# A change to a kernel

A Trainium2 kernel in Tile for eight cores. Each change is traced through the code before it is run; then its result is given, and at the end why.

## The inputs

From the reference program:

~~~python
kernel_name = 'mk_decoder_preln_d1_seqx_r8_d85b9a'
~~~

The reference program's inputs, by name, type and shape, before any split over the cores:

~~~text
x: bfloat16 [16, 56, 128]
ctx_1024: bfloat16 [16, 1500, 128]
fside_BxS2_0: bfloat16 [16, 1500]
L0_attn_qkv_w: bfloat16 [384, 128]
L0_attn_qkv_b: bfloat16 [384]
L0_attn_proj_w: bfloat16 [128, 128]
L0_attn_proj_b: bfloat16 [128]
L0_xattn_Wq: bfloat16 [128, 128]
L0_xattn_Wk: bfloat16 [128, 128]
L0_xattn_Wv: bfloat16 [128, 128]
L0_xattn_Wo: bfloat16 [128, 128]
L0_ffn_Wg: bfloat16 [128, 32]
L0_ffn_W1: bfloat16 [32, 128, 64]
L0_ffn_W2: bfloat16 [32, 64, 128]
L0_ffn_W3: bfloat16 [32, 128, 64]
L0_ffn_Ws1: bfloat16 [128, 128]
L0_ffn_Ws2: bfloat16 [128, 128]
L0_ffn_Ws3: bfloat16 [128, 128]
~~~

## The kernel

This version passes the check below.

~~~python
import math
from concourse import mybir
import concourse.bass as bass
F32 = mybir.dt.float32
BF = mybir.dt.bfloat16
I32 = mybir.dt.int32
ACT = mybir.ActivationFunctionType
ALU = mybir.AluOpType
AX = mybir.AxisListType
NB, S, D, H, HD = 2, 56, 128, 16, 8
SK, KC, NCH = 1500, 125, 12
NE, HE, NP = 32, 64, 17
T = NB * S
SCALE = 1.0 / math.sqrt(HD)
EPS = 1e-5
CAP = 448
LN_MAX = 27.0
BIAS_MAX = 40.0
def input_shard_spec():
    ax = ("core_a", "core_b", "hbm")
    return {
        "x": (ax, None, None),
        "ctx_1024": (ax, None, None),
        "fside_BxS2_0": (ax, None),
    }
def slow_path(tc, ins, out, t, ps_sc, ps_ms, ps_acc):
    nc = tc.nc
    ident, wT2, KT = t["ident"], t["wT2"], t["KT"]
    HB = HD * 2
    v = nc.vector
    with tc.sbuf_pool(name="slow", bufs=1) as sp, tc.sbuf_pool(name="slow2", bufs=2) as rp:
        S2 = sp.tile([T, S], BF, name="S2")
        v.tensor_tensor(S2[:], ident[0:T, 0:S], ident[0:T, S:T], ALU.add)
        rowI = sp.tile([T, HB], I32, name="rowI")
        nc.gpsimd.iota(rowI[:], pattern=[[0, HB]], base=0, channel_multiplier=1)
        colI = sp.tile([T, HB], I32, name="colI")
        nc.gpsimd.iota(colI[:], pattern=[[1, HB]], base=0, channel_multiplier=0)
        pm = sp.tile([T, HB], F32, name="pairm")
        cm = sp.tile([T, HB], F32, name="colm")
        v.tensor_scalar(pm[:], rowI[:], float(S), None, ALU.is_ge)
        v.tensor_scalar(cm[:], colI[:], float(HD), None, ALU.is_ge)
        v.tensor_tensor(pm[:], pm[:], cm[:], ALU.is_equal)
        def softmax_rows(src, scale, p):
            mxr = rp.tile([T, 1], F32, name="mxr")
            v.tensor_reduce(mxr[:], src, axis=AX.X, op=ALU.max)
            v.tensor_scalar(mxr[:], mxr[:], -scale, None, ALU.mult)
            smr = rp.tile([T, 1], F32, name="smr")
            nc.scalar.activation(p, src, ACT.Exp, bias=mxr[:], scale=scale, accum_out=smr[:])
            v.reciprocal(smr[:], smr[:])
            return smr
        def pick(dst, U, rinv):
            v.scalar_tensor_tensor(dst, U, rinv[:, 0:1], pm[:], ALU.mult, ALU.mult)
        def heads_to_OT(OT, b, ZZ):
            o = ps_acc()
            nc.tensor.matmul(o[:, 0:S], lhsT=ZZ[:], rhs=S2[:], start=True, stop=True)
            v.tensor_copy(OT[:, bass.ds(b * S, S)], o[:, 0:S])
        def normed_T(xs, tag):
            st6 = sp.tile([T, 6], F32, name="st6" + tag)
            mv2 = sp.tile([T, 2], F32, name="mv2" + tag)
            v.bn_stats(st6[:], xs[:])
            v.bn_aggr(mv2[:], st6[:])
            rs = sp.tile([T, 1], F32, name="rsl" + tag)
            nc.scalar.activation(rs[:], mv2[:, 1:2], ACT.Ln, bias=t["epsT"][0:T])
            nc.scalar.activation(rs[:], rs[:], ACT.Exp, scale=-0.5)
            xb = sp.tile([T, D], BF, name="xb" + tag)
            v.tensor_scalar(xb[:], xs[:], mv2[:, 0:1], rs[:, 0:1], ALU.subtract, ALU.mult)
            xbP = ps_ms()
            nc.tensor.matmul(xbP[:, 0:T], lhsT=xb[:], rhs=ident[0:T, 0:T], start=True, stop=True)
            xbT = sp.tile([128, T], BF, name="xbT" + tag)
            v.tensor_copy(xbT[:], xbP[:, 0:T])
            return xbT
        def all_heads(name, qb):
            qf = sp.tile([128, NB, H, S], BF, name=name)
            nc.gpsimd.memset(qf[:], 0.0)
            for r in range(2):
                v.tensor_copy(qf[64 * r:64 * r + 64, :, 8 * r:8 * r + 8], qb[64 * r:64 * r + 64])
            return qf[:].rearrange("p b h s -> p (b h s)")
        OT1 = sp.tile([128, T], BF, name="OT1")
        qf1 = all_heads("qf1", t["qbd1"][:])
        vz = sp.tile([S, NB, D], BF, name="vz")
        for b in range(NB):
            v.tensor_copy(vz[:, b], t["vS"][64 * b:64 * b + S])
        vz = vz[:].rearrange("p b d -> p (b d)")
        ZZ = sp.tile([T, D], BF, name="ZZ")
        with tc.For_i(0, NB, 1) as b:
            with tc.For_i(0, 8, 1) as G:
                s = ps_ms()
                nc.tensor.matmul(s[0:T, 0:S], lhsT=qf1[:, bass.ds(b * (8 * T) + G * T, T)], rhs=t["kT"][:, bass.ds(b * 64, S)],
                                 start=True, stop=True)
                p = rp.tile([T, S], BF, name="pself")
                rinv = softmax_rows(s[0:T, 0:S], SCALE, p[:])
                tp = ps_acc()
                nc.tensor.matmul(tp[0:S, 0:T], lhsT=p[:], rhs=ident[0:T, 0:T], start=True, stop=True)
                pT = rp.tile([S, T], BF, name="pTself")
                v.tensor_copy(pT[:], tp[0:S, 0:T])
                u = ps_ms()
                nc.tensor.matmul(u[0:T, 0:D], lhsT=pT[:], rhs=vz[:, bass.ds(b * D, D)], start=True, stop=True)
                pick(ZZ[:, bass.ds(G * HB, HB)], u[0:T, bass.ds(G * HB, HB)], rinv)
            heads_to_OT(OT1, b, ZZ)
        a = ps_acc()
        nc.tensor.matmul(a[0:T, 0:D], lhsT=OT1[:], rhs=t["tS0"][:, 0:128], start=True, stop=False)
        nc.tensor.matmul(a[0:T, 0:D], lhsT=t["ones1"][:], rhs=t["brow"][:, 0:128], start=False, stop=True)
        x1N = sp.tile([T, D], F32, name="x1N")
        v.tensor_tensor(x1N[:], a[0:T, 0:D], t["xN"][:], ALU.add)
        x1b = normed_T(x1N, "a")
        q2s = ps_ms()
        nc.tensor.matmul(q2s[:, 0:T], lhsT=wT2[:, 2], rhs=x1b[:], start=True, stop=True)
        q2T = sp.tile([128, T], BF, name="q2T")
        v.tensor_copy(q2T[:], q2s[:, 0:T])
        qb = sp.tile([128, NB, 8, S], BF, name="qbs")
        t["blockdiag"](qb, q2T)
        OT2 = sp.tile([128, T], BF, name="OT2")
        V2 = sp.tile([KC, NCH, D], BF, name="V2")
        bb = sp.tile([T, SK], BF, name="bb")
        qf2 = all_heads("qf2", qb[:])
        ctxf = t["ctxT"][:].rearrange("p b k -> p (b k)")
        KTf = KT[:].rearrange("p b k -> p (b k)")
        with tc.For_i(0, NB, 1) as b:
            nc.sync.dma_start(out=bb[:], in_=ins["fside_BxS2_0"][bass.ds(b, 1), :].to_broadcast([T, SK]))
            with tc.For_i(0, NCH, 1) as c:
                vp = ps_acc()
                nc.tensor.matmul(vp[0:KC, 0:D], lhsT=ctxf[:, bass.ds(b * 1508 + c * KC, KC)], rhs=wT2[:, 1],
                                 start=True, stop=True)
                v.tensor_copy(V2[:].rearrange("p c d -> p (c d)")[:, bass.ds(c * D, D)], vp[0:KC, 0:D])
            with tc.For_i(0, 8, 1) as G:
                ss = rp.tile([T, SK], F32, name="sfull")
                for q in range(3):
                    s = ps_ms()
                    nc.tensor.matmul(s[0:T, 0:500], lhsT=qf2[:, bass.ds(b * (8 * T) + G * T, T)],
                                     rhs=KTf[:, bass.ds(b * SK + 500 * q, 500)], start=True, stop=True)
                    v.scalar_tensor_tensor(ss[:, 500 * q:500 * q + 500], s[0:T, 0:500], SCALE, bb[:, 500 * q:500 * q + 500], ALU.mult, ALU.add)
                p = rp.tile([T, SK], BF, name="pcross")
                rinv = softmax_rows(ss[:], 1.0, p[:])
                pT = rp.tile([KC, NCH, T], BF, name="pTcross")
                for q in range(3):
                    tp = ps_acc()
                    for j in range(4):
                        c = 4 * q + j
                        nc.tensor.matmul(tp[0:KC, j * T:(j + 1) * T], lhsT=p[:, c * KC:(c + 1) * KC], rhs=ident[0:T, 0:T],
                                         start=True, stop=True)
                    v.tensor_copy(pT[:, 4 * q:4 * q + 4], tp[0:KC, 0:4 * T].rearrange("p (j n) -> p j n", j=4))
                u = ps_ms()
                for c in range(NCH):
                    nc.tensor.matmul(u[0:T, 0:D], lhsT=pT[:, c], rhs=V2[:, c], start=c == 0, stop=c == NCH - 1)
                pick(ZZ[:, bass.ds(G * HB, HB)], u[0:T, bass.ds(G * HB, HB)], rinv)
            heads_to_OT(OT2, b, ZZ)
        a2 = ps_acc()
        nc.tensor.matmul(a2[0:T, 0:D], lhsT=OT2[:], rhs=t["tS4"][:, 0:128], start=True, stop=True)
        x2N = sp.tile([T, D], F32, name="x2N")
        v.tensor_tensor(x2N[:], a2[0:T, 0:D], x1N[:], ALU.add)
        x2b = normed_T(x2N, "b")
        Ls = ps_ms()
        nc.tensor.matmul(Ls[0:T, 0:NE], lhsT=x2b[:], rhs=t["wgN"][:], start=True, stop=True)
        pr = sp.tile([T, NE], F32, name="pr")
        rinv = softmax_rows(Ls[0:T, 0:NE], 1.0, pr[:])
        v.tensor_scalar(pr[:], pr[:], rinv[:, 0:1], None, ALU.mult)
        efI = sp.tile([T, NE, NE], I32, name="efI")
        nc.gpsimd.iota(efI[:], pattern=[[1, NE], [-1, NE]], base=0, channel_multiplier=0)
        tie = sp.tile([T, NE, NE], F32, name="tie")
        gt = sp.tile([T, NE, NE], F32, name="gt")
        eq = sp.tile([T, NE, NE], F32, name="eq")
        own = pr[:].unsqueeze(2).to_broadcast([T, NE, NE])
        oth = pr[:].unsqueeze(1).to_broadcast([T, NE, NE])
        v.tensor_scalar(tie[:], efI[:], 0.0, None, ALU.is_gt)
        v.tensor_tensor(gt[:], oth, own, ALU.is_gt)
        v.tensor_tensor(eq[:], oth, own, ALU.is_equal)
        v.tensor_tensor(eq[:], eq[:], tie[:], ALU.mult)
        v.tensor_tensor(gt[:], gt[:], eq[:], ALU.add)
        rank = sp.tile([T, NE], F32, name="rank")
        v.tensor_reduce(rank[:], gt[:], axis=AX.X, op=ALU.add)
        sl = sp.tile([T, NE], BF, name="sl")
        v.tensor_scalar(sl[:], rank[:], 3.5, None, ALU.is_lt)
        cP = ps_acc()
        nc.tensor.matmul(cP[0:1, 0:NE], lhsT=t["onesC"][0:T], rhs=sl[:], start=True, stop=True)
        cnt = sp.tile([1, NE], BF, name="cnt")
        v.tensor_copy(cnt[:], cP[0:1, 0:NE])
        cnts = sp.tile([1, 8, NE], BF, name="cnts")
        with tc.collective(replica_groups=[list(range(8))], shared_outs=[cnts[:]], sems=1) as cc:
            (rv,) = cc.sems
            cc.remote_dma_broadcast_einops(cnts[:], cnt[:], remote_sem=rv, repeat="R p f -> S p R f")
            cc.wait_inc(rv, 16, acquire=[cnts[:]])
        lowI = sp.tile([1, 8, 8], I32, name="lowI")
        nc.gpsimd.iota(lowI[:], pattern=[[1, 8], [-1, 8]], base=0, channel_multiplier=0)
        low = sp.tile([1, 64], F32, name="low")
        v.tensor_scalar(low[:], lowI[:].rearrange("p a b -> p (a b)"), 0.0, None, ALU.is_gt)
        pid = nc.vector.partition_id()
        mine = sp.tile([1, 8], F32, name="mine")
        v.tensor_copy(mine[:], low[:, bass.ds(pid * 8, 8)])
        before = sp.tile([1, 8, NE], BF, name="before")
        v.tensor_tensor(before[:], cnts[:], mine[:].unsqueeze(2).to_broadcast([1, 8, NE]), ALU.mult)
        tri = sp.tile([T, T], BF, name="tri")
        v.tensor_scalar(tri[:], t["idI"][0:T, 0:T], 0.0, None, ALU.is_gt)
        pos = ps_ms()
        nc.tensor.matmul(pos[0:T, 0:NE], lhsT=tri[:], rhs=sl[:], start=True, stop=False)
        for r in range(8):
            nc.tensor.matmul(pos[0:T, 0:NE], lhsT=t["ones1"][:], rhs=before[:, r], start=False, stop=r == 7)
        keep = sp.tile([T, NE], F32, name="keep")
        v.tensor_scalar(keep[:], pos[0:T, 0:NE], CAP - 0.5, None, ALU.is_lt)
        v.tensor_tensor(keep[:], keep[:], sl[:], ALU.mult)
        wk = sp.tile([T, 2 + NE], BF, name="wk")
        nc.gpsimd.memset(wk[:, 0:2], 1.0)
        v.tensor_tensor(wk[:, 2:], keep[:], pr[:], ALU.mult)
        w2f = t["w2"][:].rearrange("p n d -> p (n d)")
        with tc.For_i(0, NP, 1) as p:
            hb = ps_sc()
            nc.tensor.matmul(hb[:, 0, 0:T], lhsT=t["w1"][:, bass.ds(p * 128, 128)], rhs=x2b[:], start=True, stop=True)
            nc.tensor.matmul(hb[:, 1, 0:T], lhsT=t["w3"][:, bass.ds(p * 128, 128)], rhs=x2b[:], start=True, stop=True)
            sg = rp.tile([128, T], F32, name="sgl")
            nc.scalar.activation(sg[:], hb[:, 0, 0:T], ACT.Silu)
            gl = rp.tile([128, T], BF, name="gl")
            wx = rp.tile([T, 2, HE], BF, name="wx")
            v.tensor_copy(wx[:], wk[:, bass.ds(p * 2, 2)].unsqueeze(2).to_broadcast([T, 2, HE]))
            v.tensor_tensor(sg[:], sg[:], hb[:, 1, 0:T], ALU.mult)
            wb = ps_ms()
            nc.tensor.matmul(wb[:, 0:T], lhsT=wx[:].rearrange("p a h -> p (a h)"), rhs=ident[0:T, 0:T], start=True, stop=True)
            v.tensor_tensor(gl[:], sg[:], wb[:, 0:T], ALU.mult)
            y = ps_acc()
            nc.tensor.matmul(y[0:T, 0:D], lhsT=gl[:], rhs=w2f[:, bass.ds(p * D, D)], start=True, stop=True)
            v.tensor_tensor(x2N[:], x2N[:], y[0:T, 0:D], ALU.add)
        yS = sp.tile([T, D], BF, name="yS")
        v.tensor_copy(yS[:], x2N[:])
        evS = sp.tile([T, 8, D], BF, name="evS")
        with tc.collective(replica_groups=[list(range(8))], shared_outs=[evS[:]], sems=1) as cc:
            (rv,) = cc.sems
            cc.remote_dma_broadcast_einops(evS[:], yS[:], remote_sem=rv, repeat="R p f -> S p R f")
            cc.wait_inc(rv, 16, acquire=[evS[:]])
        nc.sync.dma_start(out=out[:, :, :].rearrange("(r b) s d -> (b s) r d", b=NB), in_=evS[:])
def kernel(tc, ins, outs):
    nc = tc.nc
    out = outs[0]
    ET = mybir.EngineType
    with (
        tc.sbuf_pool(name="const", bufs=1) as cp,
        tc.sbuf_pool(name="work", bufs=1) as wp,
        tc.sbuf_pool(name="rot", bufs=4) as rp,
        tc.psum_pool(name="ps", bufs=2) as pp,
    ):
      with tc.manual_schedule(engines={ET.Activation, ET.PE, ET.DVE, ET.Pool, ET.SP}):
        def ps_sc():
            return pp.tile([128, 2, 512], F32, name="sc", tag="sc")
        def ps_ms():
            return pp.tile([128, 512], F32, name="ms", tag="ms")
        def ps_acc():
            return pp.tile([128, 512], F32, name="acc", tag="acc")
        xN = cp.tile([T, D], BF, name="xN")
        nc.sync.dma_start(out=xN[:], in_=ins["x"][:, :, :].rearrange("b s d -> (b s) d"))
        qkvN = cp.tile([128, 3, D], BF, name="qkvN")
        nc.scalar.dma_start(out=qkvN[:], in_=ins["L0_attn_qkv_w"][:, :].rearrange("(c e) d -> e c d", c=3))
        nc.scalar.preload_act_table_set("natural_log_exp_and_others")
        wN = cp.tile([128, 5, D], BF, name="wN")
        nc.sync.dma_start(out=wN[:, 0], in_=ins["L0_attn_proj_w"][:, :])
        nc.sync.dma_start(out=wN[:, 1], in_=ins["L0_xattn_Wk"][:, :])
        ctxT = cp.tile([128, NB, 1504], BF, name="ctxT")
        cf = ins["ctx_1024"][:, :, :].rearrange("b s d -> (b s) d")
        nc.sync.dma_start_transpose(ctxT[:, 0].unsqueeze(1), cf[0:1504])
        ctxTb = [ctxT[:, 0, 0:SK], ctxT[:, 1, 4:4 + SK]]
        qkvb = cp.tile([128, 3], BF, name="qkvb")
        nc.scalar.dma_start(out=wN[:, 2], in_=ins["L0_xattn_Wv"][:, :])
        biasR = cp.tile([NB * NCH, KC], BF, name="biasR")
        nc.scalar.dma_start(out=biasR[:], in_=ins["fside_BxS2_0"][:, :].rearrange("b (c p) -> (b c) p", p=KC))
        nc.sync.dma_start(out=wN[:, 3], in_=ins["L0_xattn_Wq"][:, :])
        nc.sync.dma_start_transpose(ctxT[:, 1].unsqueeze(1), cf[1496:3000])
        pbc = cp.tile([128, 1], BF, name="pbc")
        nc.sync.dma_start(out=wN[:, 4], in_=ins["L0_xattn_Wo"][:, :])
        wgN = cp.tile([128, NE], BF, name="wgN")
        w1 = cp.tile([128, NP * 128], BF, name="w1")
        w3 = cp.tile([128, NP * 128], BF, name="w3")
        w2 = cp.tile([128, NP, D], BF, name="w2")
        for wt, n, ns in ((w1, "L0_ffn_W1", "L0_ffn_Ws1"), (w3, "L0_ffn_W3", "L0_ffn_Ws3")):
            nc.sync.dma_start(out=wt[:, 0:128], in_=ins[ns][:, :])
            nc.sync.dma_start(out=wt[:, 128:].rearrange("d (e h) -> d e h", h=HE),
                              in_=ins[n][:, :, :].rearrange("e d h -> d e h"))
        nc.sync.dma_start(out=w2[:, 1:], in_=ins["L0_ffn_W2"][:, :, :].rearrange("(p a) h d -> (a h) p d", a=2))
        idI = cp.tile([128, 128], I32, name="idI")
        nc.gpsimd.iota(idI[:], pattern=[[1, 128]], base=0, channel_multiplier=-1)
        hI = cp.tile([128, 8], I32, name="hI")
        for r in range(2):
            nc.gpsimd.iota(hI[64 * r:64 * r + 64], pattern=[[-8, 8]], base=0, channel_multiplier=1)
        nc.gpsimd.dma_start(out=qkvb[:], in_=ins["L0_attn_qkv_b"][:].rearrange("(c p) -> p c", c=3))
        nc.gpsimd.dma_start(out=pbc[:], in_=ins["L0_attn_proj_b"][:].rearrange("(p o) -> p o", o=1))
        onesC = cp.tile([128, 1], BF, name="onesC")
        nc.gpsimd.memset(onesC[:], 1.0)
        fl = wp.tile([128, 5], F32, name="fl")
        nc.gpsimd.memset(fl[:], 0.0)
        lim = cp.tile([128, 5], F32, name="lim")
        nc.gpsimd.memset(lim[:, 0:2], LN_MAX)
        nc.gpsimd.memset(lim[:, 2:4], math.exp(LN_MAX))
        nc.gpsimd.memset(lim[:, 4:5], BIAS_MAX)
        st = wp.tile([1, 64], BF, name="stats")
        nc.gpsimd.memset(st[:], 0.0)
        nc.gpsimd.dma_start(out=wgN[:], in_=ins["L0_ffn_Wg"][:, :])
        nc.gpsimd.dma_start(out=w2[:, 0], in_=ins["L0_ffn_Ws2"][:, :])
        wz = cp.tile([128, 512], BF, name="wz")
        nc.vector.memset(wz[:], 0.0)
        def warm(ps, n):
            for _ in range(n):
                nc.tensor.matmul(ps, lhsT=wz[:, 0:128], rhs=wz[:, 0:ps.shape[-1]], start=True, stop=True, skip_group_check=True)
        wp0 = ps_acc()[:]
        warm(wp0, 6)
        epsT = cp.tile([128, 1], F32, name="epsT")
        nc.vector.memset(epsT[:], EPS)
        denM = cp.tile([128, 32], BF, name="denM")
        nc.vector.memset(denM[:], 1.0)
        msk = cp.tile([128, 1], F32, name="msk")
        ones1 = cp.tile([1, T], BF, name="ones1")
        nc.vector.memset(ones1[:], 1.0)
        epsM = cp.tile([128, 128], BF, name="epsM")
        em, ee = math.frexp(EPS / 64)
        eps_hi = math.ldexp(round(em * 256) / 256, ee)
        nc.gpsimd.memset(epsM[0:64], eps_hi)
        nc.gpsimd.memset(epsM[64:128], EPS / 64 - eps_hi)
        onesA = cp.tile([128, T], BF, name="onesA")
        nc.gpsimd.memset(onesA[:], 1.0)
        onesD = cp.tile([128, 128], BF, name="onesD")
        nc.vector.memset(onesD[:], 1.0 / D)
        xnT = wp.tile([128, NB, 64], BF, name="xnT")
        nc.vector.memset(xnT[:], 0.0)
        IC = cp.tile([128, 256], BF, name="IC")
        ident = IC[:, 0:128]
        nc.vector.tensor_scalar(ident, idI[:], 0.0, None, ALU.is_equal)
        nc.vector.tensor_scalar(IC[:, 128:256], ident, 1.0 / D, None, ALU.subtract)
        m8a = cp.tile([128, 8], F32, name="m8a")
        nc.vector.tensor_scalar(m8a[:], hI[:], 0.0, None, ALU.is_ge)
        nc.vector.tensor_scalar(msk[:], hI[:, 0:1], 56.0, None, ALU.is_lt)
        bst = wp.tile([T, 6], F32, name="bst")
        mv = wp.tile([T, 2], F32, name="mv")
        nc.vector.bn_stats(bst[:], xN[:])
        nc.vector.bn_aggr(mv[:], bst[:])
        rs1 = wp.tile([T, 1], F32, name="rs1")
        xcN = wp.tile([T, D], BF, name="xcN")
        nc.vector.tensor_scalar(xcN[:], xN[:], mv[:, 0:1], None, ALU.subtract)
        nc.scalar.activation(rs1[:], mv[:, 1:2], ACT.Ln, bias=epsT[0:T])
        nc.scalar.activation(rs1[:], rs1[:], ACT.Exp, scale=-0.5)
        m8 = cp.tile([128, 8], F32, name="m8")
        nc.vector.scalar_tensor_tensor(m8[:], hI[:], 7.0, m8a[:], ALU.is_le, ALU.mult)
        m8x = cp.tile([128, 8, S], BF, name="m8x")
        dg = wp.tile([T, T], BF, name="dg")
        nc.vector.tensor_scalar(dg[:], ident[0:T, 0:T], rs1[:, 0:1], None, ALU.mult)
        nc.vector.tensor_copy(m8x[:], m8[:].unsqueeze(2).to_broadcast([128, 8, S]))
        wT = cp.tile([128, 3, D], BF, name="wT")
        wT2 = cp.tile([128, 3, D], BF, name="wT2")
        wtP = ps_sc()
        for i in range(3):
            nc.tensor.matmul(wtP[:, 0, i * 128:(i + 1) * 128], lhsT=qkvN[:, i], rhs=ident, start=True, stop=True)
        nc.scalar.copy(wT[:].rearrange("p c d -> p (c d)"), wtP[:, 0, 0:384])
        xnP = ps_ms()
        nc.tensor.matmul(xnP[:, 0:T], lhsT=xcN[:], rhs=dg[:], start=True, stop=True)
        warm(wp0[:, 0:256], 1)
        nc.vector.tensor_copy(xnT[:, :, 0:S], xnP[:, 0:T].rearrange("p (b s) -> p b s", b=NB))
        m4 = cp.tile([128, 4], F32, name="m4")
        nc.vector.tensor_tensor(m4[:], m8[:, 0:4], m8[:, 4:8], ALU.add)
        nc.vector.tensor_scalar(denM[:], denM[:], msk[:, 0:1], None, ALU.mult)
        PM = cp.tile([128, 4, 256], BF, name="PM")
        OM = cp.tile([128, 4, 256], BF, name="OM")
        def mm(o, lhsT, rhs, cols):
            m = lhsT.shape[-1]
            for g in range(0, m if cols else 1, 32):
                e = min(m, g + 32) if cols else m
                nc.tensor.matmul(o[g:e], lhsT=lhsT[:, g:e], rhs=rhs, start=True, stop=True, skip_group_check=True,
                                 **({"tile_position": (0, g)} if cols else {}))
        def masked_w(dst, wi, tP, cols=False, cpy=nc.vector.tensor_copy):
            mm(tP[:, 0:256], wN[:, wi], IC[:], cols)
            tS = wp.tile([128, 256], BF, name="tS%d" % wi)
            cpy(tS[:], tP[:, 0:256])
            for h in range(4):
                nc.gpsimd.tensor_scalar(dst[:, h], tS[:], m4[:, h:h + 1], 1.0, ALU.mult, ALU.mult)
            return tS
        tS0 = masked_w(PM, 0, ps_acc(), cpy=nc.scalar.copy)
        qP = ps_sc()
        qQ = ps_ms()
        xf = xnT[:].rearrange("p b s -> p (b s)")
        nc.tensor.matmul(qQ[:, 0:128], lhsT=wT[:, 0], rhs=xf, start=True, stop=True)
        nc.tensor.matmul(qP[:, 1, 0:128], lhsT=wT[:, 1], rhs=xf, start=True, stop=True)
        nc.tensor.matmul(qP[:, 1, 256:384], lhsT=xf, rhs=wT[:, 2], start=True, stop=True)
        nc.tensor.matmul(xnP[0:KC, 128:128 + NB * NCH], lhsT=biasR[:], rhs=ident[0:NB * NCH, 0:NB * NCH], start=True, stop=True)
        warm(wp0[:, 0:256], 1)
        qT = wp.tile([128, T], BF, name="qT")
        kT = wp.tile([128, 128], BF, name="kT")
        vS = wp.tile([128, D], BF, name="vS")
        nc.vector.tensor_scalar(qT[:].rearrange("p (b s) -> p b s", b=NB),
                                qQ[:, 0:128].rearrange("p (b s) -> p b s", b=NB)[:, :, 0:S],
                                qkvb[:, 0:1], None, ALU.add)
        eb = cp.tile([KC, NB, NCH], F32, name="eb")
        nc.scalar.activation(eb[:].rearrange("p b c -> p (b c)"), xnP[0:KC, 128:128 + NB * NCH], ACT.Exp)
        nc.scalar.copy(kT[:], qP[:, 1, 0:128])
        nc.scalar.copy(vS[:], qP[:, 1, 256:384])
        KT = cp.tile([128, NB, NCH * KC], BF, name="KT")
        V = cp.tile([KC, NB, NCH, D], BF, name="V")
        ebB = cp.tile([KC, NB, NCH, 32], BF, name="ebB")
        def kv_k(b, q, ev, kv, cols=False):
            cs = slice(500 * q, 500 * q + 500)
            mm(kv[:, 0:500], wT2[:, 0], ctxTb[b][:, cs], cols)
            return lambda: ev(KT[:, b, cs], kv[:, 0:500])
        def kv_v(b, q, vp, cols=False):
            for j in range(4):
                c = 4 * q + j
                mm(vp[0:KC, 128 * j:128 * j + 128], ctxTb[b][:, c * KC:(c + 1) * KC], wT2[:, 1], cols)
            return lambda: nc.vector.tensor_tensor(
                V[:, b, 4 * q:4 * q + 4], vp[0:KC].rearrange("p (j d) -> p j d", j=4),
                eb[:, b, 4 * q:4 * q + 4].unsqueeze(2).to_broadcast([KC, 4, D]), ALU.mult)
        def blockdiag(dst, src):
            for b in range(NB):
                nc.vector.tensor_tensor(
                    dst[:, b], src[:, b * S:(b + 1) * S].unsqueeze(1).to_broadcast([128, 8, S]),
                    m8x[:], ALU.mult)
        nc.gpsimd.tensor_copy(ebB[:], eb[:].unsqueeze(3).to_broadcast([KC, NB, NCH, 32]))
        vcp, acp = nc.vector.tensor_copy, nc.scalar.copy
        qbd1 = wp.tile([128, NB, 8, S], BF, name="qbd1")
        blockdiag(qbd1, qT)
        sP = ps_sc()
        for b in range(NB):
            for r in range(2):
                nc.tensor.matmul(sP[64 * b:64 * b + 64, r, 0:448], lhsT=kT[64 * r:64 * r + 64, 64 * b:64 * b + 64],
                                 rhs=qbd1[64 * r:64 * r + 64, b].rearrange("p h s -> p (h s)"), start=True, stop=True)
        w2P = ps_acc()
        for i in range(2):
            nc.tensor.matmul(w2P[:, i * 128:(i + 1) * 128], lhsT=wN[:, 1 + i], rhs=ident, start=True, stop=True)
        nc.vector.tensor_copy(wT2[:, 0:2].rearrange("p c d -> p (c d)"), w2P[:, 0:256])
        bP = ps_ms()
        nc.tensor.matmul(bP[0:1, 0:256], lhsT=pbc[:], rhs=IC[:], start=True, stop=False)
        nc.tensor.matmul(bP[0:1, 0:256], lhsT=qkvb[:, 2:3], rhs=tS0[:], start=False, stop=True)
        brow = wp.tile([1, 256], BF, name="brow")
        nc.vector.tensor_copy(brow[:], bP[0:1, 0:256])
        p1 = wp.tile([128, 896], BF, name="p1")
        nc.scalar.activation(p1[:].rearrange("p (r n) -> p r n", r=2), sP[:, :, 0:448], ACT.Exp, scale=SCALE)
        def pv_half(o, lhs, p, rows, start, stop):
            for g in range(4):
                pr = slice(32 * g, 32 * g + 32)
                l = lhs[rows, pr] if lhs.shape[-1] == 128 else lhs[rows, 0:32]
                nc.tensor.matmul(o[pr, :], lhsT=l, rhs=p[rows, 224 * g:224 * g + 224],
                                 start=start, stop=stop, skip_group_check=True, tile_position=(rows.start, 32 * g))
        aD, aU = ps_sc(), ps_sc()
        for b in range(NB):
            pv_half(aD[:, b, 0:224], denM, p1, slice(64 * b, 64 * b + 64), True, True)
        for b in range(NB):
            pv_half(aU[:, b, 0:224], vS, p1, slice(64 * b, 64 * b + 64), True, True)
        un1 = wp.tile([128, 4, NB, S], BF, name="un1")
        ln1 = wp.tile([128, NB, 224], F32, name="ln1")
        ri = wp.tile([128, NB, 224], F32, name="ri")
        for b in range(NB):
            nc.scalar.activation(ln1[:, b], aD[:, b, 0:224], ACT.Ln)
        for b in range(NB):
            nc.scalar.activation(ri[:, b], ln1[:, b], ACT.Exp, scale=-1.0)
        v0t = ps_acc()
        xP = ps_acc()
        for k, src in enumerate((xcN, xN)):
            nc.tensor.matmul(xP[:, k * T:(k + 1) * T], lhsT=src[:], rhs=ident[0:T, 0:T], start=k == 0, stop=False, skip_group_check=True)
        for k in range(2):
            nc.tensor.matmul(xP[:, k * T:(k + 1) * T], lhsT=brow[:, 128 - 128 * k:256 - 128 * k], rhs=ones1[:], start=False, stop=False, skip_group_check=True)
        k00 = kv_k(0, 0, acp, ps_ms())
        k00()
        v00 = kv_v(0, 0, v0t)
        k01 = kv_k(0, 1, acp, ps_ms())
        k01()
        for b in range(NB):
            nc.vector.tensor_tensor(un1[:, :, b], aU[:, b, 0:224].rearrange("p (h s) -> p h s", h=4),
                                    ri[:, b].rearrange("p (h s) -> p h s", h=4), ALU.mult)
        v00()
        def proj(k):
            for h in range(4):
                nc.tensor.matmul(xP[:, k * T:(k + 1) * T], lhsT=PM[:, h, 128 - k * 128:256 - k * 128],
                                 rhs=un1[:, h].rearrange("p b s -> p (b s)"), start=False, stop=h == 3, skip_group_check=True)
        wmt = ps_sc()
        wm0 = v0t[:]
        for b in range(NB):
            for h in range(4):
                nc.tensor.matmul(xP[:, b * S:(b + 1) * S], lhsT=PM[:, h, 128:256], rhs=un1[:, h, b], start=False, stop=h == 3, skip_group_check=True)
        wqP = wmt[:, 1]
        nc.tensor.matmul(wqP[:, 0:128], lhsT=wN[:, 3], rhs=ident, start=True, stop=True)
        v01 = kv_v(0, 1, wmt[:, 0])
        k02 = kv_k(0, 2, acp, ps_ms())
        xc1 = xP[:, 0:T]
        def rstd(xc, n, tag, mid=lambda: None, post=lambda: None, pre=lambda: None):
            sq = wp.tile([128, n], BF, name="sq" + tag)
            vP = ps_ms()
            nc.tensor.matmul(vP[:, 0:n], lhsT=epsM[:], rhs=onesA[:], start=True, stop=False)
            pre()
            nc.scalar.activation(sq[:], xc, ACT.Square)
            post()
            nc.tensor.matmul(vP[:, 0:n], lhsT=onesD[:], rhs=sq[:], start=False, stop=True)
            mid()
            rs = wp.tile([128, n], F32, name="rs" + tag)
            nc.scalar.activation(rs[:], vP[:, 0:n], ACT.Ln)
            i = nc.scalar.activation(rs[:], rs[:], ACT.Exp, scale=-0.5)
            return rs
        xh = wp.tile([128, T], BF, name="xh")
        rs2 = rstd(xc1, T, "2", lambda: (nc.vector.tensor_copy(xh[:], xc1), v01(), warm(wm0, 2)),
                   lambda: nc.scalar.copy(wT2[:, 2], wqP[:, 0:128]))
        q2P = ps_ms()
        nc.tensor.matmul(q2P[:, 0:T], lhsT=wT2[:, 2], rhs=xh[:], start=True, stop=True)
        q2 = wp.tile([128, T], BF, name="q2")
        for b in range(NB):
            bs = slice(b * S, (b + 1) * S)
            nc.vector.tensor_tensor(q2[:, bs], q2P[:, bs], rs2[:, bs], ALU.mult)
        qbd2 = wp.tile([128, NB, 8, S], BF, name="qbd2")
        blockdiag(qbd2, q2)
        k02()
        proj(1)
        warm(wm0, 2)
        nc.tensor.matmul(wm0[:, 0:128], lhsT=wz[0:64, 0:128], rhs=wz[0:64, 0:128], start=True, stop=True, skip_group_check=True)
        xl = wp.tile([128, T], BF, name="xl")
        x1T = wp.tile([128, T], F32, name="x1T")
        un = [wp.tile([128, 4, S], BF, name="un%d" % b) for b in range(NB)]
        accs = [None, None]
        def scores(b, c):
            sc = ps_sc()
            for r in range(2):
                nc.tensor.matmul(sc[0:KC, r, 0:448], lhsT=KT[64 * r:64 * r + 64, b, c * KC:(c + 1) * KC],
                                 rhs=qbd2[64 * r:64 * r + 64, b].rearrange("p h s -> p (h s)"), start=True, stop=True)
            return sc
        def expo(sc):
            pt = rp.tile([KC, 896], BF, name="pt")
            nc.scalar.activation(pt[:].rearrange("p (r n) -> p r n", r=2), sc[0:KC, :, 0:448], ACT.Exp, scale=SCALE)
            return pt
        keepW = []
        lateT = []
        def late():
            if not lateT:
                lateT.append(ps_acc())
            return lateT[0]
        fill = {
            1: lambda: kv_v(0, 2, ps_ms(), True)(),
            3: lambda: kv_k(1, 0, vcp, ps_ms(), True)(),
            5: lambda: kv_v(1, 0, ps_ms(), True)(),
            7: lambda: kv_k(1, 1, vcp, ps_ms(), True)(),
            9: lambda: kv_v(1, 1, ps_ms(), True)(),
            11: lambda: kv_k(1, 2, vcp, ps_ms(), True)(),
            16: lambda: kv_v(1, 2, late(), True)(),
            18: lambda: keepW.append(masked_w(OM, 4, late(), True)),
        }
        rec = [wp.tile([128, 4, S], F32, name="rec%d" % b) for b in range(NB)]
        ln2 = wp.tile([128, 4, S], F32, name="ln2")
        dens = [None, None]
        def rec_view(b):
            return dens[b].rearrange("p (h s) -> p h s", h=4)
        def norm(b, hs=slice(0, 4)):
            nc.vector.tensor_tensor(un[b][:, hs], accs[b][:, 0:224].rearrange("p (h s) -> p h s", h=4)[:, hs], rec[b][:, hs], ALU.mult)
        steps = [(b, c) for b in range(NB) for c in range(NCH)]
        scq = [scores(*steps[0]), scores(*steps[1])]
        nc.vector.tensor_tensor(xl[:], xc1, xh[:], ALU.subtract)
        nc.vector.tensor_copy(x1T[:], xP[:, T:2 * T])
        for i, (b, c) in enumerate(steps):
            if c == 0:
                accs[b] = ps_acc()
                dens[b] = accs[b][:, 224:448] if b == 0 else ps_ms()[:, 0:224]
            pt = expo(scq.pop(0))
            if i + 2 < len(steps):
                scq.append(scores(*steps[i + 2]))
            pv_half(dens[b], ebB[:, b, c], pt, slice(0, KC), c == 0, c == NCH - 1)
            pv_half(accs[b][:, 0:224], V[:, b, c], pt, slice(0, KC), b == 1 and c == 0, c == NCH - 1)
            if i in fill:
                fill[i]()
            if i == NCH + 1:
                nc.vector.reciprocal(rec[0][:], rec_view(0))
                nc.vector.tensor_reduce(fl[:, 2:3], dens[0], axis=AX.X, op=ALU.max)
                norm(0)
            if i == NCH + 3:
                nc.vector.tensor_reduce(fl[:, 3:4], rec[0][:].rearrange("p h s -> p (h s)"), axis=AX.X, op=ALU.max)
                nc.vector.tensor_reduce(fl[:, 0:1], ln1[:].rearrange("p b n -> p (b n)"), axis=AX.X, op=ALU.max, apply_absolute_value=True)
                nc.vector.tensor_reduce(fl[0:NB * NCH, 4:5], biasR[:], axis=AX.X, op=ALU.max, apply_absolute_value=True)
        x2P = ps_ms()
        def x2mm(b, k):
            for h in range(4):
                nc.tensor.matmul(x2P[:, k * T + b * S:k * T + b * S + S], lhsT=OM[:, h, 128 - 128 * k:256 - 128 * k],
                                 rhs=un[b][:, h], start=False, stop=h == 3, skip_group_check=True)
        nc.tensor.matmul(x2P[:, 0:T], lhsT=ident, rhs=xh[:], start=True, stop=False, skip_group_check=True)
        nc.tensor.matmul(x2P[:, 0:T], lhsT=ident, rhs=xl[:], start=False, stop=False, skip_group_check=True)
        x2mm(0, 0)
        x2mm(0, 1)
        hPs = [ps_sc() if q < 2 else None for q in range(4)]
        wm = hPs[1][:, 1]
        warm(wm, 3)
        for hs in (slice(0, 2), slice(2, 4)):
            nc.scalar.activation(ln2[:, hs], rec_view(1)[:, hs], ACT.Ln)
        for hs in (slice(0, 2), slice(2, 4)):
            nc.scalar.activation(rec[1][:, hs], ln2[:, hs], ACT.Exp, scale=-1.0)
            norm(1, hs)
        nok = wp.tile([128, 1], F32, name="nok")
        okt = wp.tile([128, 5], F32, name="okt")
        nbad = wp.tile([128, 1], BF, name="nbad")
        nc.vector.tensor_reduce(fl[:, 1:2], ln2[:].rearrange("p h s -> p (h s)"), axis=AX.X, op=ALU.max, apply_absolute_value=True)
        nc.vector.scalar_tensor_tensor(okt[:], fl[:], 1.0, lim[:], ALU.mult, ALU.is_le, accum_out=nok[:])
        nc.vector.tensor_scalar(nbad[:], nok[:], -1.0, 5.0, ALU.mult, ALU.add)
        rs3 = rstd(x2P[:, 0:T], T, "3", lambda: (x2mm(1, 1), warm(wm, 4)), pre=lambda: (x2mm(1, 0), warm(wm, 2)))
        nc.scalar.preload_act_table_set("silu_and_others")
        xn3 = wp.tile([128, T], BF, name="xn3")
        nc.vector.tensor_tensor(xn3[:], x2P[:, 0:T], rs3[:], ALU.mult)
        x2 = wp.tile([128, T], F32, name="x2")
        nc.vector.tensor_tensor(x2[:], x2P[:, T:2 * T], x1T[:], ALU.add)
        W = 4 * T
        h1 = [None] * 4
        h3 = [None] * 4
        def experts(q, ks=(0, 1)):
            for k in ks:
                o, w = ((h1[q], w1), (h3[q], w3))[k]
                for j in range(4):
                    p = 1 + 4 * q + j
                    nc.tensor.matmul(o[:, j * T:(j + 1) * T], lhsT=w[:, p * 128:(p + 1) * 128], rhs=xn3[:],
                                     start=True, stop=True)
        g = wp.tile([128, NP, T], BF, name="g")
        sgs = [wp.tile([128, W], BF, name="sg%d" % q) for q in range(4)]
        wbs = [wp.tile([128, W], BF, name="wbs%d" % q) for q in range(4)]
        def silu(q):
            nc.scalar.activation(sgs[q][:], h1[q][:, 0:W], ACT.Silu)
        def gate(q, cs=slice(0, W)):
            nc.vector.tensor_tensor(sgs[q][:, cs], sgs[q][:, cs], h3[q][:, cs], ALU.mult)
        def wbc(q, wb):
            for j in range(4):
                for k in range(2):
                    e0 = 2 * (4 * q + j) + k
                    nc.tensor.matmul(wb[64 * k:64 * k + 64, j * T:(j + 1) * T], lhsT=wt[:, e0:e0 + 1].to_broadcast([T, HE]),
                                     rhs=ident[0:T, 0:T], start=True, stop=True)
        def wcp(q, wb):
            for c in (slice(0, W),) if 0 < q < 3 else (slice(0, W // 2), slice(W // 2, W)):
                nc.scalar.copy(wbs[q][:, c], wb[:, c])
        def weigh(q, eng, js=slice(0, 4)):
            cs = slice(js.start * T, js.stop * T)
            eng.tensor_tensor(g[:, 1 + 4 * q + js.start:1 + 4 * q + js.stop].rearrange("p a s -> p (a s)"),
                              sgs[q][:, cs], wbs[q][:, cs], ALU.mult)
        mP = ps_acc()
        L = mP[0:T, 0:NE]
        nc.tensor.matmul(L, lhsT=xn3[:], rhs=wgN[:], start=True, stop=True)
        for q in range(2):
            h1[q], h3[q] = (hPs[0][:, 0], hPs[0][:, 1]) if q == 0 else (ps_ms(), ps_ms())
            experts(q)
        h1s = mP[:, 128:512]
        mx = wp.tile([T, 8], F32, name="mx")
        nc.vector.max(mx[:], L)
        Lm = wp.tile([T, NE], F32, name="Lm")
        nc.vector.tensor_scalar(Lm[:], L, mx[:, 0:1], None, ALU.subtract)
        sel = wp.tile([T, NE], BF, name="sel")
        nc.vector.tensor_scalar(sel[:], L, mx[:, 3:4], None, ALU.is_ge)
        nc.tensor.matmul(h1s[:, 0:T], lhsT=w1[:, 0:128], rhs=xn3[:], start=True, stop=True)
        nc.tensor.matmul(h1s[:, 128:128 + T], lhsT=w3[:, 0:128], rhs=xn3[:], start=True, stop=True)
        nc.tensor.matmul(mP[0:1, 64:96], lhsT=onesC[0:T], rhs=sel[:], start=True, stop=True)
        nc.tensor.matmul(mP[0:1, 96:97], lhsT=onesC[:], rhs=nbad[:], start=True, stop=True)
        h1[2], h3[2] = hPs[1][:, 0], hPs[1][:, 1]
        experts(2, (0,))
        h1[3] = ps_acc()
        experts(2, (1,))
        experts(3, (0,))
        th = wp.tile([T, NE], F32, name="th")
        nc.scalar.activation(th[:], Lm[:], ACT.Tanh, scale=0.5)
        ss = wp.tile([128, T], BF, name="ss")
        silu(0)
        silu(1)
        nc.scalar.activation(ss[:], h1s[:, 0:T], ACT.Silu)
        nc.scalar.copy(st[:, 0:NE + 1], mP[0:1, 64:97])
        silu(2)
        h3[3] = ps_ms()
        experts(3, (1,))
        om = wp.tile([T, NE], F32, name="om")
        nc.vector.tensor_scalar(om[:], th[:], -1.0, 1.0, ALU.mult, ALU.add)
        nc.vector.reciprocal(om[:], om[:])
        x2h = wp.tile([128, 2, T], BF, name="x2h")
        nc.gpsimd.tensor_copy(x2h[:, 0], x2[:])
        nc.gpsimd.tensor_tensor(x2h[:, 1], x2[:], x2h[:, 0], ALU.subtract)
        e1 = wp.tile([T, NE], F32, name="e1")
        sm = wp.tile([T, 1], F32, name="sm")
        nc.vector.scalar_tensor_tensor(e1[:], th[:], 1.0, om[:], ALU.add, ALU.mult, accum_out=sm[:])
        silu(3)
        gate(0, slice(0, W // 2))
        nc.vector.reciprocal(sm[:], sm[:])
        nc.vector.tensor_tensor(g[:, 0], ss[:], h1s[:, 128:128 + T], ALU.mult)
        wt = wp.tile([T, NE], BF, name="wt")
        nc.vector.scalar_tensor_tensor(wt[:], e1[:], sm[:, 0:1], sel[:], ALU.mult, ALU.mult)
        stA = wp.tile([1, 8, 64], BF, name="stA")
        with tc.collective(replica_groups=[list(range(8))], shared_outs=[stA[:]], sems=1) as cc:
            (r0,) = cc.sems
            cc.remote_dma_broadcast_einops(stA[:], st[:], remote_sem=r0, repeat="R p f -> S p R f")
            cc.wait_inc(r0, 16, acquire=[stA[:]])
        gate(0, slice(W // 2, W))
        wbP = [ps_acc(), ps_acc(), None, ps_sc()[:, 0]]
        for q in (0, 1, 3):
            wbc(q, wbP[q])
        gate(1)
        wbP[2] = ps_ms()
        wbc(2, wbP[2])
        for q in range(4):
            wcp(q, wbP[q])
        weigh(0, nc.gpsimd, slice(0, 2))
        weigh(0, nc.gpsimd, slice(2, 4))
        gate(2)
        gate(3)
        weigh(1, nc.gpsimd, slice(0, 1))
        weigh(1, nc.vector, slice(1, 4))
        yP = [ps_acc(), ps_sc()[:, 0]]
        def ymm(lhs, rhs, start, stop):
            l = lhs.rearrange("p (q t) -> p q t", t=2)
            for t in range(2):
                nc.tensor.matmul(yP[t][64 * t:64 * t + T // 2, 0:D], lhsT=l[:, :, t], rhs=rhs, start=start, stop=stop,
                                 skip_group_check=True)
        def down(ps, first=False, last=False):
            for p in ps:
                ymm(g[:, p], w2[:, p], first and p == ps[0], last and p == ps[-1])
        down([0], first=True)
        ymm(x2h[:, 0], ident, False, False)
        ymm(x2h[:, 1], ident, False, False)
        weigh(2, nc.vector, slice(0, 2))
        weigh(2, nc.vector, slice(2, 4))
        weigh(3, nc.vector, slice(0, 2))
        weigh(3, nc.vector, slice(2, 4))
        down(range(1, 3))
        down(range(3, 5))
        down(range(6, 9))
        down(range(9, 11))
        down(range(5, 6))
        down(range(11, 13))
        down(range(13, 17), last=True)
        yO = wp.tile([T // 2, 2 * D], BF, name="yO")
        nc.scalar.copy(yO[:, 0:D], yP[0][0:T // 2, 0:D])
        nc.vector.tensor_copy(yO[:, D:2 * D], yP[1][64:64 + T // 2, 0:D])
        tot = wp.tile([1, NE + 1], F32, name="tot")
        nc.vector.tensor_reduce(tot[:], stA[:, :, 0:NE + 1].rearrange("p r f -> p f r"), axis=AX.X, op=ALU.add)
        over = wp.tile([1, NE + 1], F32, name="over")
        bad = wp.tile([1, 2], F32, name="bad")
        badI = wp.tile([1, 1], I32, name="badI")
        nc.vector.tensor_reduce(bad[:, 1:2], tot[:], axis=AX.X, op=ALU.add)
        nc.vector.tensor_scalar(tot[:, NE:NE + 1], tot[:, NE:NE + 1], 1000.0, None, ALU.mult)
        nc.vector.tensor_reduce(bad[:, 0:1], tot[:], axis=AX.X, op=ALU.max)
        nc.vector.tensor_scalar(bad[:, 0:1], bad[:, 0:1], CAP + 0.5, None, ALU.is_gt)
        nc.vector.scalar_tensor_tensor(badI[:], bad[:, 1:2], 4.0 * 8 * T + 0.5, bad[:, 0:1], ALU.is_gt, ALU.add)
        every = wp.tile([T // 2, 8, 2 * D], BF, name="every")
        with tc.collective(replica_groups=[list(range(8))], shared_outs=[every[:]], sems=1) as cc:
          (recv,) = cc.sems
          cc.remote_dma_broadcast_einops(every[:], yO[:], remote_sem=recv, repeat="R p f -> S p R f")
          cc.wait_inc(recv, 16, acquire=[every[:]])
        nc.sync.dma_start(out=out[:, :, :].rearrange("(r b) s d -> (r b s) d", b=NB).rearrange("(r q t) d -> q r (t d)", r=8, t=2), in_=every[:])
        badv = nc.values_load(badI[0:1, 0:1], min_val=0, max_val=2)
      with tc.If(badv > 0):
        slow_path(tc, ins, out, dict(
            ident=ident, wT2=wT2, KT=KT, ctxT=ctxT, epsT=epsT, qbd1=qbd1, kT=kT, vS=vS, tS0=tS0, tS4=keepW[0],
            ones1=ones1, brow=brow, xN=xN, blockdiag=blockdiag, wgN=wgN, onesC=onesC, idI=idI, w1=w1, w3=w3, w2=w2,
        ), ps_sc, ps_ms, ps_acc)
~~~

## The check

Each version is built for the chip and then run in the instruction-level simulator with its race detector on. The run must end, and the outputs must be finite and agree with the reference within bounds. A version can fail by a data race, a semaphore race, a deadlock, NaN or inf, wrong values, a read of memory that it has not written, or a refusal by the build. The simulator fills memory that was never written with NaN and refuses most reads of bytes that still belong to an earlier tile. Tile gives a tile its slot at its first write; tiles of one tag take their slots in the order in which the code first writes them, while other ready work may be reordered; a deadlock over slots is found when the kernel is built. The race detector takes semaphore waits and drains, with what follows from them, as order. Queue order serves between TensorE's matmuls and transposes, except in the row-tile case below; on another engine it does not order a compute instruction's write after an earlier compute instruction's read, whatever the distance. It also counts as data races, when nothing orders them, two engines on one PSUM bank and 32-partition quadrant, reads included; two matmuls from different row tiles of one tiling mode into one bank and quadrant; and two Pool instructions in which different Q7 cores both read or both write the same 16 partitions, the cores being counted from each operand's start partition. A wait on an engine's compute instruction covers its earlier compute instructions. Most reads of SBUF or PSUM bytes last written under another tensor's name are refused, padding included.

## Change 1, to the kernel above

~~~diff
--- before.py
+++ after.py
@@ -422,25 +422,28 @@
         brow = wp.tile([1, 256], BF, name="brow")
         nc.vector.tensor_copy(brow[:], bP[0:1, 0:256])
         p1 = wp.tile([128, 896], BF, name="p1")
-        nc.scalar.activation(p1[:].rearrange("p (r n) -> p r n", r=2), sP[:, :, 0:448], ACT.Exp, scale=SCALE)
-        def pv_half(o, lhs, p, rows, start, stop):
+        for k in range(2):
+            for_k = slice(112 * k, 112 * k + 112)
+            nc.scalar.activation(p1[:].rearrange("p (r g n) -> p r g n", r=2, g=2)[:, :, :, for_k],
+                                 sP[:, :, 0:448].rearrange("p r (g n) -> p r g n", g=2)[:, :, :, for_k], ACT.Exp, scale=SCALE)
+        def pv_half(o, lhs, p, rows, start, stop, c0=0, cn=224):
             for g in range(4):
                 pr = slice(32 * g, 32 * g + 32)
                 l = lhs[rows, pr] if lhs.shape[-1] == 128 else lhs[rows, 0:32]
-                nc.tensor.matmul(o[pr, :], lhsT=l, rhs=p[rows, 224 * g:224 * g + 224],
+                nc.tensor.matmul(o[pr, :], lhsT=l, rhs=p[rows, 224 * g + c0:224 * g + c0 + cn],
                                  start=start, stop=stop, skip_group_check=True, tile_position=(rows.start, 32 * g))
-        aD, aU = ps_sc(), ps_sc()
-        for b in range(NB):
-            pv_half(aD[:, b, 0:224], denM, p1, slice(64 * b, 64 * b + 64), True, True)
-        for b in range(NB):
-            pv_half(aU[:, b, 0:224], vS, p1, slice(64 * b, 64 * b + 64), True, True)
+        aX = [ps_sc(), ps_sc()]
+        for k in range(2):
+            for i, lhs in enumerate((denM, vS)):
+                for b in range(NB):
+                    pv_half(aX[k][:, i, 112 * b:112 * b + 112], lhs, p1, slice(64 * b, 64 * b + 64), True, True, 112 * k, 112)
         un1 = wp.tile([128, 4, NB, S], BF, name="un1")
-        ln1 = wp.tile([128, NB, 224], F32, name="ln1")
-        ri = wp.tile([128, NB, 224], F32, name="ri")
-        for b in range(NB):
-            nc.scalar.activation(ln1[:, b], aD[:, b, 0:224], ACT.Ln)
-        for b in range(NB):
-            nc.scalar.activation(ri[:, b], ln1[:, b], ACT.Exp, scale=-1.0)
+        ln1 = wp.tile([128, 2, 224], F32, name="ln1")
+        ri = wp.tile([128, 2, 224], F32, name="ri")
+        for k in range(2):
+            nc.scalar.activation(ln1[:, k], aX[k][:, 0, 0:224], ACT.Ln)
+        for k in range(2):
+            nc.scalar.activation(ri[:, k], ln1[:, k], ACT.Exp, scale=-1.0)
         v0t = ps_acc()
         xP = ps_acc()
         for k, src in enumerate((xcN, xN)):
@@ -452,9 +455,10 @@
         v00 = kv_v(0, 0, v0t)
         k01 = kv_k(0, 1, acp, ps_ms())
         k01()
-        for b in range(NB):
-            nc.vector.tensor_tensor(un1[:, :, b], aU[:, b, 0:224].rearrange("p (h s) -> p h s", h=4),
-                                    ri[:, b].rearrange("p (h s) -> p h s", h=4), ALU.mult)
+        for k in range(2):
+            nc.vector.tensor_tensor(un1[:, 2 * k:2 * k + 2].rearrange("p h b s -> p b h s"),
+                                    aX[k][:, 1, 0:224].rearrange("p (b h s) -> p b h s", b=NB, h=2),
+                                    ri[:, k].rearrange("p (b h s) -> p b h s", b=NB, h=2), ALU.mult)
         v00()
         def proj(k):
             for h in range(4):
@@ -462,9 +466,7 @@
                                  rhs=un1[:, h].rearrange("p b s -> p (b s)"), start=False, stop=h == 3, skip_group_check=True)
         wmt = ps_sc()
         wm0 = v0t[:]
-        for b in range(NB):
-            for h in range(4):
-                nc.tensor.matmul(xP[:, b * S:(b + 1) * S], lhsT=PM[:, h, 128:256], rhs=un1[:, h, b], start=False, stop=h == 3, skip_group_check=True)
+        proj(0)
         wqP = wmt[:, 1]
         nc.tensor.matmul(wqP[:, 0:128], lhsT=wN[:, 3], rhs=ident, start=True, stop=True)
         v01 = kv_v(0, 1, wmt[:, 0])
@@ -712,7 +714,6 @@
         nc.vector.tensor_copy(yO[:, D:2 * D], yP[1][64:64 + T // 2, 0:D])
         tot = wp.tile([1, NE + 1], F32, name="tot")
         nc.vector.tensor_reduce(tot[:], stA[:, :, 0:NE + 1].rearrange("p r f -> p f r"), axis=AX.X, op=ALU.add)
-        over = wp.tile([1, NE + 1], F32, name="over")
         bad = wp.tile([1, 2], F32, name="bad")
         badI = wp.tile([1, 1], I32, name="badI")
         nc.vector.tensor_reduce(bad[:, 1:2], tot[:], axis=AX.X, op=ALU.add)
~~~

### Trace

1. The hunks, in diff order.
 - Exp on `sP` becomes two activations, `k` = 0 and 1, each over 112 of every 224 columns of `p1`.
 - `pv_half` gains `c0` and `cn`; its rhs becomes `p[rows, 224 * g + c0:224 * g + c0 + cn]`.
 - `aD, aU` become `aX`, two tiles of tag `sc` ([128, 2, 512] F32, two banks each). The loops run over `k`, `i` (denM, vS) and `b`, and write `aX[k][:, i, 112 * b:112 * b + 112]`.
 - `ln1` and `ri` are [128, 2, 224], indexed by `k` instead of `b`.
 - The `un1` multiply runs per `k`, over two heads and both batches.
 - Eight 56-column matmuls into `xP` become `proj(0)`.
 - The tile `over` is removed.

2. The Exp split. Column of `p1` is 448r + 56h + s, h = 0..7. The view "p (r g n)" gives n = 224, so group r, g holds four heads. `for_k` at k = 0 is columns 0..111, local heads 0 and 1; at k = 1 it is 112..223, local heads 2 and 3. The input steps 512 over r, 224 over g, 1 over n, so three free dims; the output steps 448, 224, 1. Both have 2·2·112 = 448 elements per partition, and the two calls together write all 896 columns. `p1` is bf16 in SBUF, a legal ScalarE output, and `sP` holds fp32 written by PE on all 128 partitions. This closes.

3. Is the right rhs read? First trip k = 0, g = 0: columns 0..111, written by Exp k = 0. Middle trip k = 0, g = 3: columns 672..783, which is r = 1, g = 1, n = 0..111, also Exp k = 0. Last trip k = 1, g = 3: columns 784..895, Exp k = 1. Widths match: rhs 112, output 112. The new defaults `c0=0, cn=224` leave the calls in the cross-attention loop as they were.

4. Slots of tag `sc`, two in the pool: `wtP` 0, `qP` 1, `sP` 0, `aX[0]` 1, `aX[1]` 0. First writes of `aX[0]` need the readers of `qP` to be finished (`kT`, `vS` copies on ScalarE), which precede the Exp on that queue. First writes of `aX[1]` need both Exps to have read `sP`; the k = 1 matmuls depend on the second Exp anyway. `wmt` then takes `aX[0]`'s slot after the k = 0 multiply into `un1`, and its first write comes after `proj(0)`, which waits for `un1`. No cycle appears.

5. Which banks do the PV matmuls write, and from which row tiles? The call passes `slice(64 * b, 64 * b + 64)` as rows, and the matmul carries `tile_position=(rows.start, 32 * g)`.
 - k = 0, i = 0, b = 0, g = 0: rows 0..63, tile (0, 0), output `aX[0]` bank 0, partitions 0..31, columns 0..111.
 - k = 0, i = 0, b = 1, g = 0: rows 64..127, tile (64, 0), output `aX[0]` bank 0, partitions 0..31, columns 112..223.
 - Last pair, k = 1, i = 1, g = 3: tiles (0, 96) and (64, 96), both into `aX[1]` bank 1, partitions 96..127.
 In the replaced code the second index was `b`: `aD[:, b, 0:224]` put row tile 0 in one bank and row tile 64 in the other. Now the second index is `i`, and `b` selects only a column range inside one 2 KiB bank (224 fp32 = 896 bytes).

6. Does anything order the b = 0 matmul before the b = 1 matmul in a shared bank? The columns are disjoint, so no data dependency exists between them; both read `p1`, `denM` or `vS`, all produced earlier by other engines. Between the two come only the three other column tiles of b = 0, which are TensorE matmuls with no semaphore of their own. The check states that queue order serves between TensorE instructions except across row tiles. The Trainium skill's PSUM page says different row tiles cannot access the same PSUM bank at the same time and leaves the synchronisation to software; it records the collision as an error, or as silently wrong sums. Tile gives two TensorE instructions queue order only, which does not cover this case. Both matmuls use 64-row, 32-column tiles, so the tiling mode is one. Nothing closes the question: all sixteen pairs, two k by two i by four g, share a bank and a quadrant unordered.

7. Do the neighbouring matmuls show the same pattern in a harmless form? `sP[64 * b:64 * b + 64, r, 0:448]` is fed from rows 64r and puts each row tile r in its own bank r; `scores` does likewise with `sc[0:KC, r, 0:448]`. The cross-attention `pv_half` uses only row start 0. So step 5 is a new situation for this kernel.

8. The flags: each PV matmul has start=True and stop=True. The b = 1 start clears the written-bits of the bank in that quadrant, including those of b = 0's columns, but the Trainium skill's PSUM page says only bits are cleared, not data. No later matmul accumulates there, so the numbers survive this part.

9. Ln and Exp read `aX[k][:, 0, 0:224]`, laid out as b, h, s (112b + 56h + s), and `ri[:, k]` keeps that order. The multiply reads `aX[k][:, 1, 0:224]` viewed as "p (b h s)" and writes `un1[:, 2 * k:2 * k + 2]` permuted to b, h, s: shapes [128, 2, 2, 56] on all three, one PSUM input. Heads 2k and 2k+1 match the local heads of step 2. ScalarE reads bank 0 and VectorE bank 1, so those two do not meet. The later `fl[:, 0:1]` reduction flattens `ln1` of the same total size.

10. `proj(0)` covers `xP[:, 0:T]` with `PM[:, h, 128:256]`, all four h, start False: the same sum as the eight removed matmuls, in 112 columns. `over` is never read, so its removal changes nothing.

11. Weighing: indices, shapes, slots and values hold. The one fault is step 6: two row tiles writing one bank and quadrant with nothing between them, certain on every schedule because the code puts them there. The forecast is a data race, in the PSUM bank-conflict form, met at the k = 0 denominator matmuls for b = 0 and b = 1.

Verdict before the run: it fails with a data race (chance of passing: 4 in 100).

### Result

The version failed with a data race.

~~~text
concourse.bass_interp.WorkerRaceCondition: Worker process crashed during simulation: 1 (exit code 1), 2 (exit code 1), 3 (exit code 1), 4 (exit code 1), 5 (exit code 1), 6 (exit code 1), 7 (exit code 1), 8 (exit code 1)
Worker 1 raised bass_rust.PsumBankConflict: PSUM bank conflict (core 0): PE WRITE(sc_263) and the earlier PE WRITE(sc_263) both use PSUM bank 4, partitions 0-31, and nothing orders them: the earlier instruction is PE instruction #52 and engine PE is only synchronized with PE instructions through #42. PSUM collision: two Tensor Engine matmuls from different row tiles (stationary operands at SBUF partitions 0 and 64, tiling mode 64x32) write the same PSUM bank quadrant (partitions 0-31 and 0-31) without ordering. The PE array runs different row tiles of one tiling mode concurrently; on trn2 this [cut]
Prior Instruction I-265 :  PE Matmult wait:S[Activation_88]>=8 out=[dt.float32@sc_263_set:[[1024, 32], [1, 112]]] in=[dt.bfloat16@p1_260_set:[[896, 64], [1, 112]], dt.bfloat16@denM_165_set:[[32, 64], [1, 32]]] start_tensor_calc=True stop_tensor_calc=True tile_size=(64, 32) tile_position=(0, 0) ldweights=False  layer=timed_kernel
Current Instruction I-269 :  PE Matmult out=[dt.float32@sc_263_set+112:[[1024, 32], [1, 112]]] in=[dt.bfloat16@p1_260_set+57344:[[896, 64], [1, 112]], dt.bfloat16@denM_165_set+2048:[[32, 64], [1, 32]]] start_tensor_calc=True stop_tensor_calc=True tile_size=(64, 32) tile_position=(64, 0) ldweights=False  layer=timed_kernel
Prior Instruction Traceback:
File "kernel.py", line 439, in kernel
pv_half(aX[k][:, i, 112 * b:112 * b + 112], lhs, p1, slice(64 * b, 64 * b + 64), True, True, 112 * k, 112)
File "kernel.py", line 433, in pv_half
nc.tensor.matmul(o[pr, :], lhsT=l, rhs=p[rows, 224 * g + c0:224 * g + c0 + cn],
~~~

## Trying a fix

Steps 5 and 6 found it: I-265, tile_position=(0, 0), is b = 0; I-269, tile_position=(64, 0), is b = 1 at `sc_263_set+112`; both write bank 4, partitions 0-31. Repair: `b` must choose the bank, `i` the columns, with readers following.

~~~diff
--- before.py
+++ after.py
@@ -437,10 +437,10 @@
             for i, lhs in enumerate((denM, vS)):
                 for b in range(NB):
-                    pv_half(aX[k][:, i, 112 * b:112 * b + 112], lhs, p1, slice(64 * b, 64 * b + 64), True, True, 112 * k, 112)
+                    pv_half(aX[k][:, b, 112 * i:112 * i + 112], lhs, p1, slice(64 * b, 64 * b + 64), True, True, 112 * k, 112)
         un1 = wp.tile([128, 4, NB, S], BF, name="un1")
         ln1 = wp.tile([128, 2, 224], F32, name="ln1")
         ri = wp.tile([128, 2, 224], F32, name="ri")
         for k in range(2):
-            nc.scalar.activation(ln1[:, k], aX[k][:, 0, 0:224], ACT.Ln)
+            nc.scalar.activation(ln1[:, k].rearrange("p (b n) -> p b n", b=NB), aX[k][:, :, 0:112], ACT.Ln)
         for k in range(2):
             nc.scalar.activation(ri[:, k], ln1[:, k], ACT.Exp, scale=-1.0)
@@ -458,5 +458,5 @@
         for k in range(2):
             nc.vector.tensor_tensor(un1[:, 2 * k:2 * k + 2].rearrange("p h b s -> p b h s"),
-                                    aX[k][:, 1, 0:224].rearrange("p (b h s) -> p b h s", b=NB, h=2),
+                                    aX[k][:, :, 112:224].rearrange("p b (h s) -> p b h s", h=2),
                                     ri[:, k].rearrange("p (b h s) -> p b h s", b=NB, h=2), ALU.mult)
         v00()
~~~

Row tile 0 now writes only bank 0 of each `aX[k]`, row tile 64 only bank 1. Each bank holds 224 fp32, 896 of 2048 bytes. Ln and the multiply now read both banks, but `ri` puts the multiply after Ln, and Ln waits for the matmuls. The order b, h, s stays, with three free dims at most. A later fault hidden by this early stop is the main remaining risk. Chance of passing: 88 in 100.

The patched version passed the check.

The run confirms that nothing the check refuses remains; the patched version was not run on a chip. The patch cures the fault and keeps both `k` halves. It gives up one overlap: each Ln now shares its banks with the `vS` matmuls of the same `k`, which Tile puts before it, while the failing version kept Ln's bank apart. The three edits were run together, so none is proven alone.

## Why change 1 failed

The rule is in the check: queue order serves between TensorE instructions except across row tiles, so two row tiles of one tiling mode may not write one PSUM bank and quadrant unless something else orders them. Disjoint columns do not help.

Before the change, `aD[:, b, 0:224]` and `aU[:, b, 0:224]` gave each row tile its own bank.

The fault is real on a chip too: the Trainium skill's PSUM page measured error 1004 for such pairs at four or more fp32 columns per matmul, and these write 112.

The trace in hindsight. Steps 5 and 6 decided it: they name tiles (0, 0) and (64, 0), columns 0..111 and 112..223 of one bank, and the absence of anything that orders them. The count of sixteen pairs, 2 by 2 by 4, holds.

Step 6 says "Between the two come only the three other column tiles of b = 0". That is so for g = 0 only. For g = 1 to 3, three matmuls also lie between the two of a pair, but g of them belong to b = 1. They order nothing either, so the verdict stands.

Step 9 has false words: "Ln and Exp read `aX[k][:, 0, 0:224]`". Only Ln reads it; the Exp reads `ln1[:, k]` in SBUF. Nothing in the verdict rests on this.

Step 9 also says "ScalarE reads bank 0 and VectorE bank 1, so those two do not meet", which is true of the failing version. The multiply also reads `ri[:, k]`, which ScalarE makes after both Ln reads; that dependency orders the two engines in the patched version too, where Ln and the multiply read the same banks.

The run showed no second fault. The slot, `p1` index and `proj(0)` findings are borne out by the patched version, which keeps the tiles `aX`, the split Exp, the body of `pv_half` and `proj(0)`.

To carry over. When a change re-indexes a PSUM tile so that a loop variable which also picks the matmul's start partition in SBUF no longer picks the bank, list for each bank and 32-partition quadrant the row tiles that write it; disjoint columns do not separate them.
